# A change to a kernel

A Trainium2 kernel in raw Bass. Each change is traced through the code before it is run; then its result is given, and at the end why.

## The inputs

The reference program's inputs, by name, type and shape:

~~~text
L0_attn_x: float32 [1, 2048, 512]
L0_attn_ln1_g: float32 [512]
L0_attn_ln1_b: float32 [512]
L0_attn_ln2_g: float32 [512]
L0_attn_ln2_b: float32 [512]
L0_attn_tm_g: float32 [512]
L0_attn_tm_b: float32 [512]
L0_attn_time_decay: float32 [512]
L0_attn_time_first: float32 [512]
L0_attn_Wk: float32 [512, 512]
L0_attn_Wv: float32 [512, 512]
L0_attn_Wr: float32 [512, 512]
L0_attn_Wo: float32 [512, 512]
L0_attn_bo: float32 [512]
L0_attn_cm_g: float32 [512]
L0_attn_cm_b: float32 [512]
L0_attn_Wck: float32 [512, 2048]
L0_attn_Wcv: float32 [2048, 512]
L0_attn_Wcr: float32 [512, 512]
L0_ffn_gate_w: float32 [512, 32]
L0_ffn_e_bias: float32 [32]
L0_ffn_Wu: float32 [32, 512, 256]
L0_ffn_Wd: float32 [32, 256, 512]
L0_ffn_Wsu: float32 [512, 1024]
L0_ffn_Wsd: float32 [1024, 512]
~~~

## The kernel

This version passes the check below. Parts that the changes do not touch are left out, as marked.

~~~python
import concourse.bass as bass
from concourse import mybir
from contextlib import ExitStack
F = mybir.dt.float32
R = mybir.dt.float32r
HALF = mybir.dt.float16
I32 = mybir.dt.int32
U32 = mybir.dt.uint32
ALU = mybir.AluOpType
ACT = mybir.ActivationFunctionType
AX = mybir.AxisListType.X
P = 128
T, H = 2048, 512
NT = T // P
# ... lines 15 to 17 left out
C = H // P
# ... lines 19 to 22 left out
E, EI, TOPK, GROUPS = 32, 256, 4, 4
ROUTE_SCALE = 2.5
EPS_OUT, EPS_IN = 1e-5, 1e-12
SLOT_TILES = T * TOPK // P + E
GROUP = 12
GROUP_MUL, GROUP_SHIFT = (1 << 17) // GROUP + 1, 17
PACK = 6
OWNER_BITS = 5
assert E == 1 << OWNER_BITS and SLOT_TILES % GROUP == 0 and GROUP % 4 == 0
assert all(n * GROUP_MUL >> GROUP_SHIFT == n // GROUP and n * GROUP_MUL < 1 << 24 for n in range(SLOT_TILES))
KB = 1024
SBUF0 = 16512
class Steps:
    def __init__(self, engine, sem, base=0):
        self.engine, self.sem, self.base, self.k = engine, sem, base, 0
    def do(self, instruction):
        self.k += 1
        instruction.then_inc(self.sem, 1)
        return self.k
    def sync(self, apart=False):
        (wait_apart if apart else type(self.engine).wait_ge)(self.engine, self.sem, self.base + self.k)
def wait_apart(engine, sem, value):
    engine.wait_ge(sem, value)
    engine.nop(nofuse=True)
def program(nc, a, out, scratch):
    ctx = ExitStack()
    sem_names = {}
    def sem(name):
        if name not in sem_names:
            sem_names[name] = ctx.enter_context(nc.semaphore(name))
        return sem_names[name]
    def at(name, shape, dt, kb):
        return nc.alloc_sbuf_tensor_at(name, shape, dt, offset=SBUF0 + int(kb * KB))
# ... lines 56 to 66 stand in the diff
        onesq = at("onesq", [P, P], F, 201)
        sbc = at("sbc", [P, H], F, 201.5)
        tf = at("tf", [P, C], F, 203.5)
        omtf = at("omtf", [P, C], F, 203.53125)
        ages = at("ages", [P, NT], F, 203.5625)
        mean0 = at("mean0", [P, NT], F, 203.625)
        rstd0 = at("rstd0", [P, NT], F, 203.6875)
        zrow = at("zrow", [P, H], HALF, 203.75)
        nsc = at("nsc", [P, 16, BT], F, 204.75)
        nsci = at("nsci", [P, 2, BT], I32, 205)
        bns = at("bns", [P, BT, 6], F, 205.0625)
        bna = at("bna", [P, BT, 2], F, 205.1875)
        tri = at("tri", [P, P], F, 205.25)
        wck = [at(f"wck_{s}", [P, C, CI], R, 32 * n) for n, s in enumerate(("hi", "lo"))]
        wcr = [at(f"wcr_{s}", [P, C, H], R, 64 + 8 * n) for n, s in enumerate(("hi", "lo"))]
        g1b = at("g1b", [P, 4, H], F, 80)
        tdb = at("tdb", [P, H], F, 88)
        bob = at("bob", [P, H], F, 205.75)
        xb = at("xb", [P, BT, H], F, 92)
        x1 = at("x1", [P, BT, H], F, 100)
        xln = at("xln", [P, BT, H], F, 108)
        dec = at("dec", [P, BT, H], F, 116)
        xlnT = at("xlnT", [P, C, BLK + 1], F, 124)
        mx = at("mx", [P, C, BLK], F, 132.25)
        mixT = [at(f"mixT_{s}", [P, C, BLK], R, 140.25 + 8 * n) for n, s in enumerate(("hi", "lo"))]
        zo = at("zo", [P, 2, H], F, 156.25)
        wr = [at(f"wr_{s}", [P, C, H], R, 160.25 + 8 * n) for n, s in enumerate(("hi", "lo"))]
        raw = at("raw", [P, C * H], F, 176.25)
        stage = at("stage", [P, C, 2, H], R, 184.25)
# ... lines 96 to 104 left out
        hb = at("hb", [P, BT, H], F, 128)
# ... lines 106 to 111 left out
        gwf = at("gwf", [P, C, E], F, 181.5)
        sgT = at("sgT", [E, BLK], F, 182)
        tmp = at("tmp", [P, BT, H], F, 186)
        scores = at("scores", [P, NT, E], F, 194)
        wsu = [at(f"wsu_{s}", [P, C, SI], R, 16 * n) for n, s in enumerate(("hi", "lo"))]
        wsd = [at(f"wsd_{s}", [P, NSI, H], R, 32 + 16 * n) for n, s in enumerate(("hi", "lo"))]
        hTb = at("hTb", [P, 2, 2, C, BLK], R, 64)
        so = at("so", [P, BT, H], F, 112)
        raw3 = [at("raw3a", [P, 2, C * 2 * P], F, 120), at("raw3b", [P, 2, C * 2 * P], F, 96)]
        big = [at(f"big{n}", [P, NT, E], F, kb) for n, kb in enumerate((186, 188, 190, 192, 196, 198))]
        cmp4 = at("cmp4", [P, E, E], F, 186)
        hot_p = at("hot_p", [P, 2, NT, P], HALF, 172.5)
        hot_q = at("hot_q", [P, 2, NT, SLOT_TILES], HALF, 152.5)
        iota_p = at("iota_p", [P, P], F, 180.5)
        iota_q = at("iota_q", [P, SLOT_TILES], F, 181)
        token = at("token", [P, NT], F, 181.375)
        four = at("four", [P, NT], F, 181.4375)
        before = at("before", [P, GROUPS, GROUPS], F, 181.5)
        top8 = at("top8", [P, NT, 8], F, 181.5625)
        ebias = at("ebias", [P, E], F, 182.0625)
        small = at("small", [P, 8, NT * GROUPS], F, 182.1875)
        smi = at("smi", [P, 2, NT * GROUPS], I32, 184.1875)
        slot_i = at("slot_i", [P, TOPK, NT], I32, 184.6875)
        share = at("share", [P, NT, E], F, 158.5)
        ends_i = at("ends_i", [P, E], I32, 185.1875)
        owner_i = at("owner_i", [P, SLOT_TILES], I32, 185.3125)
        passes_i = at("passes_i", [P, 2], I32, 185.6875)
        ids = at("ids", [P, SLOT_TILES], I32, 206.0)
        rows_i = at("rows_i", [P, SLOT_TILES], I32, 206.5)
        spare = at("spare", [P, SLOT_TILES], F, 207)
        hot_f = at("hot_f", [P, NT, SLOT_TILES], HALF, 96)
# ... lines 143 to 149 stand in the diff
        yo = at("yo", [P, YRING, H], F, 14)
        wds = at("wds", [P, 2, 2, EI // P * H], R, 34)
        idc = at("idc", [P, GROUP + 4], I32, 103.5)
        idy = at("idy", [P, GROUP], I32, 103.625)
        last = [at(f"last{n}", [P, 8, NT // 8 * H], F, kb) for n, kb in enumerate((104, 64))]
        bank = [ctx.enter_context(nc.psum_tensor(f"bank{i}", [P, 512], F)) for i in range(8)]
        block = ctx.enter_context(nc.Block())
        RSQRT_STEPS = 3 + 9
        def rsqrt(dve, st, v, y):
            half, t = nsci[:, 0], nsc[:, 15]
            st.do(nc.vector.tensor_scalar(half, v.bitcast(I32), 1, None, ALU.logical_shift_right))
            st.sync()
            st.do(nc.vector.tensor_scalar(nsci[:, 1], half, -1.0, float(0x5F3759DF), ALU.mult, ALU.add))
            st.sync()
            st.do(nc.vector.tensor_copy(y, nsci[:, 1].bitcast(F)))
            for _ in range(3):
                st.sync()
                st.do(nc.vector.scalar_tensor_tensor(out=t, in0=y, scalar=-0.5, in1=y, op0=ALU.mult, op1=ALU.mult))
                st.sync()
                st.do(nc.vector.tensor_tensor(t, t, v, ALU.mult))
                st.sync()
                st.do(nc.vector.scalar_tensor_tensor(out=y, in0=t, scalar=1.5, in1=y, op0=ALU.add, op1=ALU.mult))
            st.sync()
        STATS_STEPS = 2 * BT + 1
        NORM_A = STATS_STEPS + 2 * RSQRT_STEPS + 6
        NORM_B = STATS_STEPS + RSQRT_STEPS + 3 * BT - 1
        S1 = NORM_A + NORM_B
        def stats(dve, st, src, eps):
            for j in range(BT):
                st.do(nc.vector.bn_stats(bns[:, j], src[:, j]))
            st.sync(apart=True)
            for j in range(BT):
                st.do(nc.vector.bn_aggr(bna[:, j], bns[:, j]))
            st.sync()
            st.do(nc.vector.tensor_scalar(nsc[:, 1], bna[:, :, 1], eps, None, ALU.add))
            st.sync()
        def dve_norms_a(dve, b):
# ... lines 187 to 189 left out
            rsqrt(dve, st, nsc[:, 1], nsc[:, 2])
            mean_b, rstd_b = mean0[:, bass.ds(b * BT, BT)], rstd0[:, bass.ds(b * BT, BT)]
            st.do(nc.vector.tensor_scalar(mean_b, bna[:, :, 0], 1.0, None, ALU.mult))
            st.do(nc.vector.tensor_scalar(rstd_b, nsc[:, 2], 1.0, None, ALU.mult))
            st.do(nc.vector.tensor_tensor(nsc[:, 3], nsc[:, 2], nsc[:, 2], ALU.mult))
            st.sync()
            st.do(nc.vector.tensor_tensor(nsc[:, 3], nsc[:, 3], bna[:, :, 1], ALU.mult))
            st.sync()
            st.do(nc.vector.tensor_scalar(nsc[:, 3], nsc[:, 3], EPS_IN, None, ALU.add))
            st.sync()
            rsqrt(dve, st, nsc[:, 3], nsc[:, 4])
            st.do(nc.vector.tensor_tensor(nsc[:, 4], nsc[:, 4], nsc[:, 2], ALU.mult))
            st.sync()
            assert st.k == NORM_A, (st.k, NORM_A)
        def dve_norms_b(dve, b):
            st = Steps(dve, sem("s1_dve"), b * S1 + NORM_A)
            for j in range(BT):
                i = nc.vector.scalar_tensor_tensor(out=x1[:, j], in0=xb[:, j], scalar=bna[:, j, 0:1],
# ... lines 208 to 210 left out
            for j in range(BT):
                st.do(nc.vector.scalar_tensor_tensor(out=x1[:, j], in0=x1[:, j], scalar=nsc[:, 4, j:j + 1],
# ... lines 213 to 215 left out
            rsqrt(dve, st, nsc[:, 1], nsc[:, 2])
            for j in range(BT):
                st.do(nc.vector.scalar_tensor_tensor(out=x1[:, j], in0=x1[:, j], scalar=bna[:, j, 0:1],
# ... lines 219 to 221 left out
            for j in range(BT):
                nc.vector.scalar_tensor_tensor(out=xln[:, j], in0=x1[:, j], scalar=nsc[:, 2, j:j + 1],
# ... lines 224 to 313 left out
        def stage1_gpsimd(pool):
# ... lines 315 to 322 left out
            nc.gpsimd.iota(ages[:], [[-P, NT]], base=T - 1, channel_multiplier=-1,
# ... lines 324 to 373 left out
                for c in range(C):
                    i = nc.tensor.matmul(bank[4][:, h:h + 1], pv[:, c, h * P:(h + 1) * P], onesq[:, 0:1],
                                         start=c == 0, stop=c == C - 1)
            i.then_inc(sem("vm_in"), 1)
        def pe_row(pe):
            pe.wait_ge(sem("vmb_in"), C)
            pe.wait_ge(sem("wo_in"), 16)
            for h in range(C):
                i = nc.tensor.matmul(bank[5][:], vmb[:, h], wo[:, h], start=h == 0, stop=h == C - 1)
            i.then_inc(sem("srow_in"), 1)
        def stage1_tensor(pe):
            pe.sem_inc(sem("m_done"), 1)
            pe.wait_ge(sem("cst"), 5)
            for c in range(C):
                nc.tensor.matmul(bank[c][:], zrow[:, 0:P], zrow[:], start=True, stop=False)
            with pe.Fori(0, NB - 1) as b:
                pe_block1(pe, b)
            pe_block1(pe, NB - 1, last=True)
        def split_product(dst, lhs, rhs, n):
            parts = [(0, 0), (0, 1), (1, 0)]
            for c in range(n):
                for k, (l, r) in enumerate(parts):
                    i = nc.tensor.matmul(dst, lhs(l, c), rhs(r, c), start=c == 0 and k == 0,
                                         stop=c == n - 1 and k == 2)
            return i
        def vec(name):
            return a[name].partition_broadcast(P)
        x_rows = a["L0_attn_x"][0].rearrange("(b j p) d -> b p j d", j=BT, p=P)
        wck_rows = a["L0_attn_Wck"].rearrange("(c p) n -> c p n", p=P)
# ... lines 403 to 408 stand in the diff
                sp.dma_start(g1b[:, n], vec(f"L0_attn_{v}")).then_inc(sem("par_in"), 16)
            sp.dma_start(tdb[:], vec("L0_attn_time_decay")).then_inc(sem("par_in"), 16)
            sp.dma_start(bob[:], vec("L0_attn_bo")).then_inc(sem("par_in"), 16)
            sp.dma_start(tf[:], a["L0_attn_time_first"].rearrange("(c p) -> p c", p=P),
                         allow_slow_non_contiguous=True).then_inc(sem("par_in"), 16)
            sp.dma_start(raw[:].rearrange("p (c n) -> p c n", c=C), square("L0_attn_Wr")).then_inc(sem("raw_in"), 16)
            for name, credit in (("x_free", 1), ("xt_free", 1), ("xt_in", 2), ("z_free", 2), ("zo_st0", 16),
                                 ("zo_st1", 16), ("wst", 16)):
                sp.sem_inc(sem(name), credit)
            sp.wait_ge(sem("wlo"), 1)
            sp.dma_start(raw[:], wck_rows[0]).then_inc(sem("raw_in"), 16)
            sync_tokens(sp, 1)
            with sp.Fori(0, NB - 2) as b:
                sync_block1(sp, b, tokens=True)
            sync_block1(sp, NB - 2)
            sync_block1(sp, NB - 1, last=True)
        def sync_tokens(sp, b):
            wait_apart(sp, sem("x_free"), b + 1)
            sp.dma_start(xb[:], x_rows[bass.ds(b, 1)].rearrange("a p j d -> p (a j) d")).then_inc(sem("x_in"), 16)
        def sync_block1(sp, b, tokens=False, last=False):
            wait_apart(sp, sem("wlo"), 2 * b + 2)
            sp.dma_start(raw[:].rearrange("p (c n) -> p c n", c=C),
                         wcv_rows[bass.ds(b, 1)].rearrange("a p c n -> p (a c) n")).then_inc(sem("raw_in"), 16)
            if tokens:
                sync_tokens(sp, b + 2)
            if last:
                sync_squares(sp)
            wait_apart(sp, sem("wlo"), 2 * b + 3)
            if not last:
                sp.dma_start(raw[:], wck_rows[bass.ds(b + 1, 1)].rearrange("a p n -> p (a n)")).then_inc(sem("raw_in"), 16)
            if last:
                store_wcv(sp, b)
                sync_ahead(sp)
            for j in range(BT):
                wait_apart(sp, sem("z_free"), b * BT + j + 3)
                sp.dma_start(z_d[bass.ds((b * BT + j) * P, P)], zo[:, j % 2]).then_inc(sem(f"zo_st{j % 2}"), 16)
                if j == 1 and not last:
                    store_wcv(sp, b)
        def store_wcv(sp, b):
            sp.dma_start(wcv_d[bass.ds(b * C, C)].rearrange("c p m -> p c m"),
                         stage[:].bitcast(F).rearrange("p c s n -> p c (s n)")).then_inc(sem("wst"), 16)
        def sync_squares(sp):
            sp.wait_ge(sem("xln_in"), NB * BT)
            sp.dma_start(wv[:], square("L0_attn_Wv")).then_inc(sem("wv_in"), 16)
            sp.wait_ge(sem("dec_in"), NB * BT)
            sp.dma_start(wo[:], square("L0_attn_Wo")).then_inc(sem("wo_in"), 16)
        def sync_ahead(sp):
            sp.wait_ge(sem("m_fin"), 1)
            sp.dma_start(f1[:, 0], x_rows[0]).then_inc(sem("x2_in"), 16)
            sp.wait_ge(sem("xt_free"), NB + 1)
            sp.wait_ge(sem("zo_st0"), 32 + 16)
            sp.wait_ge(sem("zo_st1"), 32 + 16)
            sp.dma_start(f2[:], z_rows[0]).then_inc(sem("zl_in"), 16)
            sp.dma_start(raw[:].rearrange("p (c n) -> p c n", c=C), square("L0_attn_Wcr")).then_inc(sem("raw_in"), 16)
            for n, v in enumerate(("ln2_g", "ln2_b", "cm_g", "cm_b")):
                sp.dma_start(g2b[:, n], vec(f"L0_attn_{v}")).then_inc(sem("par2_in"), 16)
            sp.wait_ge(sem("x2_in"), 16)
# ... lines 466 to 471 stand in the diff
            st = Steps(dve, sem("front_dve"), b * FRONT)
            wait_apart(dve, sem("x2_in"), 16 * b + 16)
            if not isinstance(b, int):
                wait_apart(dve, sem("ht_st"), 16 * C * (b - 1) + 16)
                wait_apart(dve, sem("lg_in"), b - 1)
            for j in range(BT):
                st.do(nc.vector.tensor_scalar(tmp[:, j], xx(b, j), mean0[:, bass.ds(b * BT + j, 1)],
                                              rstd0[:, bass.ds(b * BT + j, 1)], ALU.subtract, ALU.mult))
            return st
        def dve_front(dve, b, st=None):
            if st is None:
                st = dve_front_x(dve, b)
            for j in range(BT):
                dve.wait_ge(sem("zs_in"), b * BT + j + 1)
                st.do(nc.vector.tensor_tensor(f2[:, j], f2[:, j], sbc[:], ALU.mult))
            st.sync()
            for j in range(BT):
                st.do(nc.vector.tensor_tensor(f2[:, j], f2[:, j], tmp[:, j], ALU.add))
            st.sync()
            for j in range(BT):
                st.do(nc.vector.tensor_tensor(xx(b, j), xx(b, j), f2[:, j], ALU.add))
            for n in (0, 2):
                stats(dve, st, f2, EPS_IN)
                rsqrt(dve, st, nsc[:, 1], nsc[:, 2])
                for j in range(BT):
                    st.do(nc.vector.scalar_tensor_tensor(out=f2[:, j], in0=f2[:, j], scalar=bna[:, j, 0:1],
                                                         in1=g2b[:, n], op0=ALU.subtract, op1=ALU.mult))
                st.sync()
                for j in range(BT):
                    i = nc.vector.scalar_tensor_tensor(out=f2[:, j], in0=f2[:, j], scalar=nsc[:, 2, j:j + 1],
                                                       in1=g2b[:, n + 1], op0=ALU.mult, op1=ALU.add)
                    st.do(i) if n == 0 else i.then_inc(sem("xc_in"), 1)
                if n == 0:
                    st.sync()
            dve.wait_ge(sem("xc_in"), b * BT + BT)
            assert st.k == FRONT, (st.k, FRONT)
        def dve_lo_xc(dve, b):
            for c in range(C):
                dve.wait_ge(sem("hiT_in"), b * C + c + 1)
                nc.vector.tensor_tensor(xcT[1][:, c, 1:BLK + 1], bank[6 + c % 2][:], xcT[0][:, c, 1:BLK + 1],
                                        ALU.subtract).then_inc(sem("loT_in"), 1)
        def dve_tail_a(dve, b):
            dve.wait_ge(sem("vc_done"), 2 + NCI * (b + 1))
            dve.wait_ge(sem("h_st"), 16 * b + 16)
            for j in range(BT):
                nc.vector.tensor_tensor(hb[:, j], rc[:, j], bank[j][:], ALU.mult).then_inc(sem("u_in"), 1)
        def dve_tail_b(dve, b):
            st = Steps(dve, sem("tail_dve"), b * TAIL)
            dve.wait_ge(sem("u_in"), 4 + b * BT + BT)
            for j in range(BT):
                nc.vector.tensor_tensor(xx(b, j), xx(b, j), hb[:, j], ALU.add).then_inc(sem("xp_in"), 1)
            wait_apart(dve, sem("xp_in"), b * BT + BT)
# ... lines 524 to 530 stand in the diff
        def dve_lo_h(dve, b):
            for c in range(C):
                dve.wait_ge(sem("hiTH_in"), b * C + c + 1)
                nc.vector.tensor_tensor(hT[c][:, 1], bank[6 + c % 2][:], hT[c][:, 0],
                                        ALU.subtract).then_inc(sem("loTH_in"), 1)
        def stage2_vector(dve, front):
            dve.wait_ge(sem("par2_in"), 16 * 4)
            dve_front(dve, 0, front)
            dve.wait_ge(sem("z_in"), NB * BT)
            for s in range(2):
                nc.vector.memset(xcT[s][:, :, 0:1].bitcast(F), 0.0).then_inc(sem("carry2"), 1)
            dve_lo_xc(dve, 0)
            dve.wait_ge(sem("gwhi"), 1)
            nc.vector.tensor_tensor(gw[1][:], gwf[:], gw[0][:], ALU.subtract).then_inc(sem("gwlo"), 1)
            dve_front(dve, 1)
            with dve.Fori(1, NB - 1) as b:
                dve_lo_xc(dve, b)
                dve_tail_a(dve, b - 1)
                dve_tail_b(dve, b - 1)
                dve_lo_h(dve, b - 1)
                dve_front(dve, b + 1)
            dve_lo_xc(dve, NB - 1)
            dve_tail_a(dve, NB - 2)
            dve_tail_b(dve, NB - 2)
            dve_lo_h(dve, NB - 2)
            lo3(dve, nc.vector, *ORDER3[:3])
            dve_tail_a(dve, NB - 1)
            lo3(dve, nc.vector, ORDER3[3])
            dve_tail_b(dve, NB - 1)
# ... lines 560 to 580 left out
        def act_inner(act, n, i, router=None):
            act.wait_ge(sem("kc_in"), n + 1)
            act.wait_ge(sem("klo_in"), n + 1)
            nc.scalar.activation(ra[:, i % 2], bank[4 + i % 2][:], ACT.Relu).then_inc(sem("kc_free"), 1)
# ... lines 585 to 619 left out
        def stage2_scalar(act):
            act.wait_ge(sem("gwf_in"), 16)
            nc.scalar.activation(gw[0][:], gwf[:], ACT.Copy).then_inc(sem("gwhi"), 1)
# ... lines 623 to 652 left out
        def pe_turn_norm(pe, b, c):
            if c >= 2:
                pe.wait_ge(sem("loTH_in"), 8 + b * C + c - 1)
            for j in range(BT):
                m = nc.tensor.transpose(bank[6 + c % 2][:, j * P:(j + 1) * P], hb[:, j, c * P:(c + 1) * P], ident[:])
# ... lines 658 to 726 left out
        def sp_tail2(sp, b):
# ... lines 728 to 731 left out
            sp.dma_start(h_rows[bass.ds(b, 1)].rearrange("a p j d -> p (a j) d"), hb[:]).then_inc(sem("h_st"), 16)
# ... lines 733 to 737 left out
        def sp_block2(sp, b, first=False, last=False):
            def ring(i):
                n = b * NCI + i
                if not (first and i < 4):
                    wait_apart(sp, sem("vc_done"), n - 1)
                sp.dma_start(vring[:, i % 4].bitcast(F), wcv_d[i]).then_inc(sem(f"vr_in{i % 4}"), 16)
            if not last:
                wait_apart(sp, sem("trT_in"), b * C + C)
                sp.dma_start(f2[:], z_rows[bass.ds(b + 1, 1)].rearrange("a p j d -> p (a j) d")).then_inc(sem("zl_in"), 16)
            for i in range(4):
                ring(i)
            if not first:
                sp_tail2(sp, b - 1)
                if not last:
                    wait_apart(sp, sem("xp_st"), 16 * b)
                    sp.dma_start(f1[:, bass.ds((b + 1) & 1, 1)].rearrange("p a j d -> p (a j) d"),
                                 x_rows[bass.ds(b + 1, 1)].rearrange("a p j d -> p (a j) d")).then_inc(sem("x2_in"), 16)
            ring(4)
            if not first:
                sp_hT(sp, b - 1)
            for i in range(5, NCI):
                ring(i)
        def stage2_sync(sp):
            for name, credit in (("u_in", 4), ("h_st", 16), ("kc_free", 2), ("klo_in", 2), ("vc_done", 2),
                                 ("loTH_in", 8), ("ht_st", 16),
                                 ("bs_st", 16), ("xt4", 2), ("u4", 2), ("r4", 2), ("at4", 2), ("al4", 2),
                                 ("d4", 2), ("y4", 2)):
                sp.sem_inc(sem(name), credit)
            sp.wait_ge(sem("cst"), 5)
            for n in range(2):
                for u in range(2):
# ... lines 769 to 775 stand in the diff
            sp.wait_ge(sem("wst"), 16 * NB + 16)
            sp_block2(sp, 0, first=True)
            with sp.Fori(1, NB - 1) as b:
                sp_block2(sp, b)
            sp_block2(sp, NB - 1, last=True)
        N3 = NB * NCI
        BETWEEN_AT = 2
        def pe_block3(pe, b, router=False, between=None):
            pe.wait_ge(sem("hb_in"), 16 * b + 16)
            def down(i):
                if i == 0:
                    if b == 0:
                        pe.wait_ge(sem("u_in"), NB * BT + 4)
                    else:
                        pe.wait_ge(sem("sh_in"), b * BT)
                pe.wait_ge(sem(f"wsd_lo{i // 4}"), i % 4 // 2 + 1)
                pe_inner_down(pe, N3 + b * NSI + i, i, NSI - 1, lambda s: wsd[s][:, i])
            rhs = lambda s, c: hTb[:, bass.ds(b & 1, 1), s, c].rearrange("p a t -> p (a t)")
            def up(i):
                pe.wait_ge(sem(f"wsu_lo{i // 4}"), i % 4 // 2 + 1)
                pe_inner_up(pe, N3 + b * NSI + i, i, wsu, rhs)
            for i in range(NSI):
                pe_inner(pe, NB - 1, i, N3 + b * NSI + i, up, down, router, NB * BT)
                if i == BETWEEN_AT and between:
                    between(pe)
            down(NSI - 2)
            down(NSI - 1)
        def pe_counts(pe):
            pe.wait_ge(sem("sel_in"), 1)
# ... lines 805 to 824 left out
        def act_hi3(act, *parts):
            for which, k in parts:
                act.wait_ge(sem(f"raw3_in{k % 2}"), 32 * (k // 2) + 32)
# ... lines 828 to 852 left out
                act_block3(act, b)
        def pool_numbers(pool):
            pool.wait_ge(sem("sc_in"), NB)
            nc.gpsimd.iota(iota_p[:], [[1, P]], base=0, channel_multiplier=0, allow_small_or_imprecise_dtypes=True)
            nc.gpsimd.iota(iota_q[:], [[1, SLOT_TILES]], base=0, channel_multiplier=0, allow_small_or_imprecise_dtypes=True)
            nc.gpsimd.iota(token[:], [[P, NT]], base=1, channel_multiplier=1, allow_small_or_imprecise_dtypes=True)
            nc.gpsimd.iota(four[:], [[TOPK, NT]], base=0, channel_multiplier=0, allow_small_or_imprecise_dtypes=True)
            nc.gpsimd.iota(spare[:], [[0, SLOT_TILES // 2], [P, 2]], base=T + 1, channel_multiplier=1,
                           allow_small_or_imprecise_dtypes=True)
            nc.gpsimd.memset(before[:], 1.0).then_inc(sem("num_in"), 1)
            pool.wait_ge(sem("num_in"), 1)
            nc.gpsimd.affine_select(out=before[:], in_=before[:], compare_op=ALU.is_gt, fill=0.0, base=0,
                                    pattern=[[1, GROUPS], [-1, GROUPS]], channel_multiplier=0).then_inc(sem("num_in"), 1)
        def pool_block3(pool, b, first=False, last=False):
            for i in range(NSI):
                pool_inner(pool, N3 + b * NSI + i, i)
                if first and i < 4:
                    lo3(pool, nc.gpsimd, ORDER3[4 + i])
                if first and i == TH_AT + 2:
                    pool_numbers(pool)
            if last:
                first_gathers(pool)
        def stage3_gpsimd(pool):
            pool_block3(pool, 0, first=True)
            with pool.Fori(1, NB - 1) as b:
                pool_block3(pool, b)
            pool_block3(pool, NB - 1, last=True)
        def sp_raw3(sp, k):
            if k >= 2:
# ... lines 882 to 894 stand in the diff
            sp.dma_start(wd4[:, s].rearrange("p (c n) -> p c n", n=H),
                         wd_rows[bass.ds(e, 1)].rearrange("a p c i -> p (a c) i")).then_inc(sem(f"w4_in{s}"), 16)
        def landed(sp, r, s):
            wait_apart(sp, sem(f"w4_in{s}"), 32 * r + 32)
            sp.sem_inc(sem("win"), 1)
        def first_experts(sp):
            sp.wait_ge(sem("wsu_lo1"), 2)
            sp.wait_ge(sem("wsd_lo1"), 2)
            sp.wait_ge(sem("lg_in"), NB)
            for s in range(4):
                load(sp, s, s)
        def stage3_sync(sp):
            sp.wait_ge(sem("trT_in"), NB * C)
            sp_raw3(sp, 0)
            sp_raw3(sp, 1)
            sp.wait_ge(sem("ht_st"), 16 * C + 16)
            sp.wait_ge(sem("rcp_in"), NB * BT)
            sp_hTb(sp, 0)
            sp_raw3(sp, 2)
            sp_raw3(sp, 3)
            sp.wait_ge(sem("hb_in"), 16)
            sp.wait_ge(sem("vc_done"), 2 + N3)
            sp_hTb(sp, 1)
            sp_tail2(sp, NB - 1)
            sp_hT(sp, NB - 1)
            sp.wait_ge(sem("sc_in"), NB)
            sp.dma_start(ebias[:], a["L0_ffn_e_bias"].partition_broadcast(P)).then_inc(sem("eb_in"), 16)
            for b in range(NB):
                if b + 2 < NB:
                    sp.wait_ge(sem("kc_in"), N3 + (b + 1) * NSI)
                    sp.wait_ge(sem("hb_in"), 16 * (b + 2))
                    if b + 2 == NB - 1:
                        sp.wait_ge(sem("ht_st"), 16 * C * NB + 16)
                    sp_hTb(sp, b + 2)
                if b == 1:
                    first_experts(sp)
# ... lines 931 to 937 stand in the diff
                sp.wait_ge(sem("sh_in"), (b + 1) * BT)
                sp.dma_start(shx_rows[b], so[:]).then_inc(sem("bs_st"), 16)
        def routing_vector(dve):
            st = Steps(dve, sem("route"))
            v = nc.vector
            def run(instruction):
                st.do(instruction)
                st.sync()
            tt = lambda o, x, y, op: run(v.tensor_tensor(o, x, y, op))
            dve.wait_ge(sem("eb_in"), 16)
            dve.wait_ge(sem("num_in"), 2)
            sfc, wa, wb, sel, wc, wd = (m[:] for m in big)
            sc = scores[:]
            per_tile = lambda m: m.unsqueeze(2).to_broadcast([P, NT, E])
            tt(sfc, sc, ebias[:].unsqueeze(1).to_broadcast([P, NT, E]), ALU.add)
            g8 = sfc.rearrange("p n (g k) -> p (n g) k", k=8)
            hi, lo = (m.rearrange("p n e -> p (n e)")[:, 0:256].rearrange("p (g k) -> p g k", k=4) for m in (wa, wb))
            t, u = (m.rearrange("p n e -> p (n e)")[:, 256:384].rearrange("p (g k) -> p g k", k=2) for m in (wa, wb))
            tt(hi, g8[:, :, 0:4], g8[:, :, 4:8], ALU.max)
            tt(lo, g8[:, :, 0:4], g8[:, :, 4:8], ALU.min)
            for w in (2, 1):
                a0, a1, b0, b1 = hi[:, :, 0:w], hi[:, :, w:2 * w], lo[:, :, 0:w], lo[:, :, w:2 * w]
                tt(t[:, :, 0:w], a0, a1, ALU.min)
                tt(u[:, :, 0:w], b0, b1, ALU.max)
                tt(a0, a0, a1, ALU.max)
                tt(b0, t[:, :, 0:w], u[:, :, 0:w], ALU.max)
            gs = small[:, 0].rearrange("p (n g) -> p n g", g=GROUPS)
            tt(gs, hi[:, :, 0].rearrange("p (n g) -> p n g", g=GROUPS), lo[:, :, 0].rearrange("p (n g) -> p n g", g=GROUPS), ALU.add)
            shape4 = [P, NT, GROUPS, GROUPS]
# ... lines 967 to 1003 left out
            v.tensor_scalar(share[:], wa, ROUTE_SCALE, None, ALU.mult).then_inc(sem("share_in"), 1)
# ... lines 1005 to 1096 left out
        def x_count(i, t):
            return 16 * (GROUP // XRING) * i + 16 * (t // XRING) + 16
# ... lines 1099 to 1102 left out
        def stage4_tensor(pe):
            def tin(i, t, u):
                s = t % XRING
                pe.wait_ge(sem(f"xg_in{s}"), x_count(i, t))
                pe.wait_ge(sem("xt4"), GROUP * i + t + 1)
                for c in range(C):
                    m = nc.tensor.transpose(bank[u][:, c * P:(c + 1) * P], xg[s][:, c * P:(c + 1) * P], ident[:])
                m.then_inc(sem("t4"), 1)
            def up(g, u, e):
                pe.wait_ge(sem("win"), e + 1)
                pe.wait_ge(sem("xt4"), g + 3)
                pe.wait_ge(sem("r4"), g + 1)
                for c in range(C):
                    m = nc.tensor.matmul(bank[2 + u][:, 0:EI], xT4[:, u, c * P:(c + 1) * P],
                                         slot_of(wu4[:, :, c * EI:(c + 1) * EI], e), start=c == 0, stop=c == C - 1)
                m.then_inc(sem("u4"), 1)
            def turn(g, u):
                pe.wait_ge(sem("s4"), g + 1)
                pe.wait_ge(sem("al4"), g + 1)
                for c in range(EI // P):
                    m = nc.tensor.transpose(bank[4 + u][:, c * P:(c + 1) * P], a4[:, u, c * P:(c + 1) * P], ident[:])
                m.then_inc(sem("at4"), 1)
            def down(g, u):
# ... lines 1126 to 1128 left out
                split_product(bank[6 + u][:], lambda s, c: aT4[:, u, s, c * P:(c + 1) * P],
                              lambda s, c: wds[:, u, s, c * H:(c + 1) * H], EI // P).then_inc(sem("d4"), 1)
            def step(i, t, u, e):
                g = GROUP * i + t
                up(g, u, e)
                tin(i, t + 1, 1 - u)
                down(g - 1, 1 - u)
                turn(g, u)
            pe.wait_ge(sem("sh_in"), NB * BT)
            pe.wait_ge(sem("owner_in"), 1)
            passes = passes_of(pe)
            tin(0, 0, 0)
            up(0, 0, first_owners(pe, 1)[0])
            tin(0, 1, 1)
            turn(0, 0)
            with pe.Fori(0, PASSES - 1) as i, pe.If(i < passes):
                for k, e in owners(pe, GROUP * i + 1):
                    step(i, 1 + k, (1 + k) % 2, e)
            rest = GROUP * passes
            last = rest + GROUP - 1
            for k, e in owners(pe, rest + 1, GROUP - 1):
                if k < GROUP - 2:
                    step(passes, 1 + k, (1 + k) % 2, e)
            up(last, 1, e)
            down(last - 1, 0)
            turn(last, 1)
            down(last, 1)
        def stage4_scalar(act):
            def x_in(g, u):
                act.wait_ge(sem("t4"), g + 1)
                act.wait_ge(sem("u4"), g + 1)
                nc.scalar.activation(xT4[:, u], bank[u][:], ACT.Copy).then_inc(sem("xt4"), 1)
# ... lines 1161 to 1167 stand in the diff
                nc.scalar.activation(aT4[:, u, 0], bank[4 + u][:, 0:EI], ACT.Copy).then_inc(sem("ah4"), 1)
            def w_hi(g, u, e):
                act.wait_ge(sem("d4"), g + 1)
                wait_apart(act, sem("win"), e + 1)
                nc.scalar.activation(wds[:, u, 0], slot_of(wd4, e), ACT.Copy).then_inc(sem("wh4"), 1)
            def take_y(i, t, u, e, first=False):
                g = GROUP * i + t
                act.wait_ge(sem("d4"), g + 3)
                if not first:
                    act.wait_ge(sem(f"y_st{u}"), (g - u) * 8 - 8 * YRING + 16)
                nc.scalar.activation(yo[:, t % YRING], bank[6 + u][:], ACT.Copy,
                                     scale=xg[t % XRING][:, bass.ds(H + e, 1)]).then_inc(sem("y4"), 1)
            def step(i, t, before, e, more=True, first=False):
                g, u = GROUP * i + t, t % 2
                a_hi(g - 1, 1 - u)
                w_hi(g, u, e)
                relu(g, u)
                if more:
                    x_in(g + 1, 1 - u)
                take_y(i, t - 1, 1 - u, before, first)
            act.wait_ge(sem("vc_done"), 2 + N4)
            act.wait_ge(sem("owner_in"), 1)
            passes = passes_of(act)
            early = first_owners(act, YRING + 1)
            w_hi(0, 0, early[0])
            x_in(0, 0)
            relu(0, 0)
            x_in(1, 1)
            for t in range(1, YRING + 1):
# ... lines 1197 to 1205 left out
        def stage4_vector(dve):
            def square4(g, u):
                dve.wait_ge(sem("r4"), g + 3)
                nc.vector.tensor_tensor(a4[:, u], a4[:, u], a4[:, u], ALU.mult).then_inc(sem("s4"), 1)
            def a_lo(g, u):
                dve.wait_ge(sem("ah4"), g + 1)
                nc.vector.tensor_tensor(aT4[:, u, 1], bank[4 + u][:, 0:EI], aT4[:, u, 0],
                                        ALU.subtract).then_inc(sem("al4"), 1)
            def w_lo(g, u, e):
                dve.wait_ge(sem("wh4"), g + 1)
                nc.vector.tensor_tensor(wds[:, u, 1], slot_of(wd4, e), wds[:, u, 0], ALU.subtract).then_inc(sem("wl4"), 1)
            def step(g, u, e):
                a_lo(g - 1, 1 - u)
                square4(g, u)
                w_lo(g, u, e)
            dve.wait_ge(sem("owner_in"), 1)
            passes = passes_of(dve)
            w_lo(0, 0, first_owners(dve, 1)[0])
            square4(0, 0)
            with dve.Fori(0, PASSES - 1) as i, dve.If(i < passes):
                for k, e in owners(dve, GROUP * i + 1):
                    step(GROUP * i + 1 + k, (1 + k) % 2, e)
            rest = GROUP * passes
            last = rest + GROUP - 1
            for k, e in owners(dve, rest + 1, GROUP - 1):
                step(rest + 1 + k, (1 + k) % 2, e)
            a_lo(last, 1)
        HALF_PASS = GROUP // 2
        def gather(pool, t, col):
            pool.indirect_dma_start(out=xg[t % XRING][:], out_offset=None, in_=h_d,
                                    in_offset=bass.IndirectOffsetOnAxis(ap=idc[:, col:col + 1].bitcast(U32), axis=0)
                                    ).then_inc(sem(f"xg_in{t % XRING}"), 16)
        def first_gathers(pool):
            pool.wait_ge(sem("ids_in"), 1)
            nc.gpsimd.tensor_copy(idc[:, GROUP:GROUP + 4], ids[:, 0:4]).then_inc(sem("idc_in"), 1)
# ... lines 1241 to 1247 stand in the diff
            def add_rows(i, k):
                g = GROUP * i + k
                wait_apart(pool, sem("y4"), g + 3)
                u = k % 2
                if not isinstance(g, int) or g > 1:
                    wait_apart(pool, sem(f"y_st{u}"), (g - u) * 8)
                pool.indirect_dma_start(out=(res_d, shx_d)[u], out_offset=bass.IndirectOffsetOnAxis(ap=idy[:, k:k + 1].bitcast(U32), axis=0),
                                        in_=yo[:, k % YRING], in_offset=None, compute_op=ALU.add).then_inc(sem(f"y_st{u}"), 16)
            def fetch(i, k):
                wait_apart(pool, sem("y4"), GROUP * i + k + 4 - XRING + 3)
                gather(pool, k + 4, k)
            def slab(tile, of, name, at, n, first, counted):
                nc.gpsimd.tensor_copy(tile[:, at:at + n], of[:, bass.ds(first, n)]).then_inc(sem(name), 1)
                wait_apart(pool, sem(name), counted)
            def second_half(i, n):
                for s in range(XRING):
                    wait_apart(pool, sem(f"xg_in{s}"), x_count(i, s))
                slab(idc, ids, "idc_in", HALF_PASS, n, GROUP * i + 4 + HALF_PASS, 2 * i + 3)
                slab(idy, rows_i, "idy_in", HALF_PASS, HALF_PASS, GROUP * i + HALF_PASS, 2 * i + 2)
            def next_first_half(i):
                for t in range(4, 4 + HALF_PASS):
                    wait_apart(pool, sem(f"xg_in{t % XRING}"), x_count(i, t))
                slab(idc, ids, "idc_in", 0, HALF_PASS, GROUP * i + GROUP + 4, 2 * i + 4)
                slab(idy, rows_i, "idy_in", 0, HALF_PASS, GROUP * i + GROUP, 2 * i + 3)
            def whole_pass(i):
                for k in range(GROUP):
                    if k == HALF_PASS - 1:
                        second_half(i, HALF_PASS)
                    if k == HALF_PASS + 2:
# ... lines 1277 to 1309 left out
        def stage5_sync(sp):
# ... lines 1311 to 1313 left out
            for n in range(PARTS):
                for to, rows in zip(last, (res_d, shx_d)):
                    sp.dma_start(to[:, n], part_rows(rows[0:T])[:, n]).then_inc(sem(f"last_in{n}"), 16)
# ... lines 1317 to 1358 left out
def kernel(**inputs):
# ... lines 1360 to 1369 left out
    out = nc.dram_tensor("out", (1, T, H), _mybir.dt.float32, kind="ExternalOutput").ap()
# ... lines 1371 to 1373 left out
~~~

## The check

Each version is built for the chip and then run in the instruction-level simulator with its race detector on. The run must end, and the outputs must be finite and agree with the reference within bounds. A version can fail by a data race, a semaphore race, a deadlock, NaN or inf, wrong values, a read of memory that it has not written, or a refusal by the build. The simulator fills memory that was never written with NaN and refuses most reads of bytes that still belong to an earlier tile.

## Change 1, to the kernel above

~~~diff
--- before.py
+++ after.py
@@ -56,11 +56,11 @@
     with ctx:
         z_d = scratch("z_d", [T, H])
         wcv_d = scratch("wcv_d", [NCI, P, 2 * H])
-        h_d = scratch("h_d", [T, H + E])
+        h_d = scratch("h_d", [T, H + 2 * E])
         hT_d = scratch("hT_d", [NB, P, 2, C, BLK])
         res_d, shx_d = (scratch(name, [T + 2 * P, H]) for name in ("res_d", "shx_d"))
         z_rows, xp_rows, h_rows = (m.rearrange("(b j p) d -> b p j d", j=BT, p=P) for m in (z_d, res_d[0:T], h_d[:, 0:H]))
-        share_rows = h_d[:, H:H + E].rearrange("(n p) e -> p n e", p=P)
+        share_rows = h_d[:, H:H + 2 * E].rearrange("(n p) (u e) -> p n u e", p=P, u=2)
         shx_rows = shx_d[0:T].rearrange("(b j p) d -> b p j d", j=BT, p=P)
         spare_rows = [m[T:T + 2 * P].rearrange("(n p) (u d) -> p n u d", p=P, u=2) for m in (res_d, shx_d)]
         ident = at("ident", [P, P], F, 200.5)
@@ -143,7 +143,7 @@
         wu4 = at("wu4", [P, 4, C * EI], F, 120)
         wd4 = at("wd4", [P, 4, EI // P * H], F, 136)
         XRING, YRING = 6, 4
-        xg = [at(f"xg{n}", [P, H + E], F, 2.125 * n + (96 if n < 3 else 64)) for n in range(XRING)]
+        xg = [at(f"xg{n}", [P, H + 2 * E], F, 2.25 * n + (96 if n < 3 else 64)) for n in range(XRING)]
         xT4 = at("xT4", [P, 2, C * P], F, 0)
         a4 = at("a4", [P, 2, EI], F, 8)
         aT4 = at("aT4", [P, 2, 2, EI], R, 10)
@@ -403,6 +403,8 @@
         wcv_rows = a["L0_attn_Wcv"].rearrange("(g c p) n -> g p c n", c=C, p=P)
         def square(name):
             return a[name].rearrange("(c p) n -> p c n", p=P)
+        def spread(name):
+            return a[name].rearrange("(p c) n -> p c n", p=P)
         def stage1_sync(sp):
             sp.dma_start(xb[:], x_rows[0]).then_inc(sem("x_in"), 16)
             for n, v in enumerate(("ln1_g", "ln1_b", "tm_g", "tm_b")):
@@ -466,6 +468,8 @@
             sp.dma_start(f1[:, 1], x_rows[1]).then_inc(sem("x2_in"), 16)
         TH_AT = 3
         FRONT, TAIL = 4 * BT + 2 * (STATS_STEPS + RSQRT_STEPS) + 3 * BT, STATS_STEPS + RSQRT_STEPS
+        def interleaved(m):
+            return m.rearrange("p (q c) -> p c q", c=C)
         def xx(b, j):
             return f1[:, bass.ds(b & 1, 1), j].rearrange("p a d -> p (a d)")
         def dve_front_x(dve, b):
@@ -524,7 +528,7 @@
             stats(dve, st, f1[:, bass.ds(b & 1, 1)].rearrange("p a j d -> p (a j) d"), EPS_OUT)
             rsqrt(dve, st, nsc[:, 1], nsc[:, 2])
             for j in range(BT):
-                nc.vector.tensor_scalar(hb[:, j], xx(b, j), bna[:, j, 0:1], nsc[:, 2, j:j + 1],
+                nc.vector.tensor_scalar(hb[:, j].rearrange("p (c q) -> p c q", c=C), interleaved(xx(b, j)), bna[:, j, 0:1], nsc[:, 2, j:j + 1],
                                         ALU.subtract, ALU.mult).then_inc(sem("h_in"), 1)
             dve.wait_ge(sem("h_in"), b * BT + BT)
             assert st.k == TAIL, (st.k, TAIL)
@@ -769,7 +773,7 @@
                     for rows in spare_rows:
                         sp.dma_start(rows[:, n, u], zrow[:].bitcast(F)).then_inc(sem("spare_st"), 16)
             sp.wait_ge(sem("wlo"), 2 * NB + 2)
-            sp.dma_start(gwf[:], square("L0_ffn_gate_w")).then_inc(sem("gwf_in"), 16)
+            sp.dma_start(gwf[:], spread("L0_ffn_gate_w")).then_inc(sem("gwf_in"), 16)
             sp.wait_ge(sem("zo_st0"), 32 * NB + 16)
             sp.wait_ge(sem("zo_st1"), 32 * NB + 16)
             sp.wait_ge(sem("sbc_in"), 1)
@@ -882,13 +886,13 @@
                 sp.wait_ge(sem("wsu_lo0"), k - 1)
                 sp.wait_ge(sem("wsd_lo0"), k - 1)
             sp.dma_start(raw3[k % 2][:, 0].rearrange("p (c n) -> p c n", c=C),
-                         square("L0_ffn_Wsu")[:, :, 2 * k * P:2 * (k + 1) * P]).then_inc(sem(f"raw3_in{k % 2}"), 16)
+                         spread("L0_ffn_Wsu")[:, :, 2 * k * P:2 * (k + 1) * P]).then_inc(sem(f"raw3_in{k % 2}"), 16)
             sp.dma_start(raw3[k % 2][:, 1].rearrange("p (c n) -> p c n", c=2),
                          square("L0_ffn_Wsd")[:, 2 * k:2 * k + 2]).then_inc(sem(f"raw3_in{k % 2}"), 16)
         def sp_hTb(sp, b):
             sp.dma_start(hTb[:, b % 2].bitcast(F), hT_d[b]).then_inc(sem("hb_in"), 16)
-        wu_rows = a["L0_ffn_Wu"].rearrange("e (c p) i -> e p c i", p=P)
-        wd_rows = a["L0_ffn_Wd"].rearrange("e (c p) i -> e p c i", p=P)
+        wu_rows = a["L0_ffn_Wu"].rearrange("e (p c) i -> e p c i", p=P)
+        wd_rows = a["L0_ffn_Wd"].rearrange("e (p c) i -> e p c i", p=P)
         def load(sp, e, s):
             sp.dma_start(wu4[:, s].rearrange("p (c n) -> p c n", c=C),
                          wu_rows[bass.ds(e, 1)].rearrange("a p c i -> p (a c) i")).then_inc(sem(f"w4_in{s}"), 16)
@@ -931,7 +935,8 @@
                 if b == 1:
                     sp.wait_ge(sem("share_in"), 1)
                     sp.wait_ge(sem("h_st"), 16 * NB + 16)
-                    sp.dma_start(share_rows, share[:]).then_inc(sem("share_st"), 16)
+                    for u in range(2):
+                        sp.dma_start(share_rows[:, :, u], share[:]).then_inc(sem("share_st"), 16)
                 if b == 2:
                     for s in range(3):
                         landed(sp, 0, s)
@@ -1161,7 +1166,8 @@
             def relu(g, u):
                 act.wait_ge(sem("u4"), g + 3)
                 act.wait_ge(sem("at4"), g + 1)
-                nc.scalar.activation(a4[:, u], bank[2 + u][:, 0:EI], ACT.Relu).then_inc(sem("r4"), 1)
+                nc.scalar.activation(a4[:, u].rearrange("t (c p) -> t c p", p=P),
+                                     bank[2 + u][:, 0:EI].rearrange("t (p c) -> t c p", p=P), ACT.Relu).then_inc(sem("r4"), 1)
             def a_hi(g, u):
                 act.wait_ge(sem("at4"), g + 3)
                 act.wait_ge(sem("d4"), g + 1)
@@ -1241,7 +1247,7 @@
             nc.gpsimd.tensor_copy(idc[:, 0:HALF_PASS], ids[:, 4:4 + HALF_PASS]).then_inc(sem("idc_in"), 1)
             wait_apart(pool, sem("idc_in"), 2)
             pool.wait_ge(sem("h_st"), 16 * NB + 16)
-            pool.wait_ge(sem("share_st"), 16)
+            pool.wait_ge(sem("share_st"), 32)
             gather(pool, 0, GROUP)
             gather(pool, 1, GROUP + 1)
         def stage4_gpsimd(pool):
~~~

### Trace

1. Hunks in order.
   - (a) `h_d` grows from [2048, 544] to [2048, 576]. `share_rows` becomes a [p, n, u, e] view of columns 512..575.
   - (b) The `xg` tiles grow to 576 floats at a 2.25 KB pitch.
   - (c) `spread` views rows as `(p c)`.
   - (d) `interleaved` views columns as `(q c) -> c q`.
   - (e) The normalised store into `hb` is permuted (semaphore `h_in`).
   - (f) `gwf` is loaded through `spread`.
   - (g) `Wsu` is loaded into `raw3` through `spread`, and `Wu` and `Wd` use `(p c)`.
   - (h) There are two share DMAs instead of one, on `share_st`.
   - (i) The relu in stage 4 reads `bank[2 + u]` with stride 2 and writes `a4[:, u]` in permuted order.
   - (j) The pool wait on `share_st` goes from 16 to 32.

2. Sizes. `xb` at 92 and `x1` at 100 with shape [P, BT, 512] F give BT = 4. `xlnT`, with 4 x (BLK+1) x 4 bytes from 124 up to `mx` at 132.25, gives BLK = 512. So NB = 4, NT = 16, C = 4, and `SLOT_TILES` = 64 + 32 = 96.

3. (a) Columns. `H:H + 2 * E` is 512..575, which split as (u e) with u = 2 gives e = 32. `share_rows[:, :, u]` is [128, 16, 32], the shape of `share[:]` ([P, NT, E]). The last dim is contiguous on both sides. `h_rows` takes `h_d[:, 0:H]` with row pitch 576. A gather reads whole rows of `h_d`, so are columns 544..575 ever unwritten? The loop `for u in range(2)` writes 512..543 and 544..575 for all (n p) = 2048 rows. Every byte of the row has a writer.

4. (h, j) Count on `share_st`. Printed increments are two DMAs of 16 each and no credit for this name appears in `stage2_sync`. The only printed wait is now 32. The Trainium skill's DMA page says that two DMAs sharing a semaphore make intermediate values ambiguous, because completions of the later one can fill the count of the earlier. A wait at 16 would therefore be unsafe. The wait at 32 is the full sum and cannot be met until both have landed. `h_st` is waited at 16 * 4 + 16 = 80, the credit plus four stores, so columns 0..511 have landed too. This closes for `first_gathers`. Later gathers sit on the same pool stream behind that wait.

5. (b) Placement. Width is 576 x 4 = 2304 B = 2.25 KB, equal to the pitch, so neighbours abut without overlap. `xg[0..2]` are at 96, 98.25 and 100.5, ending at 102.75. `idc` starts at 103.5. `xg[3..5]` are at 64 + 6.75 = 70.75, 73 and 75.25, ending at 77.5 (76.75 before). The new bytes are 102.375..102.75 and 76.75..77.5.

6. Who else uses those bytes? In the lower area `hTb` spans 64..96: slot 0 is 64..80 and slot 1 is 80..96. The last block b = 3 reads slot 1, so `xg[3..5]` touch only slot 0, as before, ending below 80. In the upper area `raw3b` covers 96..104, containing both the old and new extents. `hot_f` has 16 x 96 x 2 = 3072 B, 96..99, and meets `xg[0]` and `xg[1]` in both layouts. Its consumers precede `ids_in`, by the naming; the exact lines are left out.

7. `last[1]` at 64 has parts of 4 KB. `xg[3]` at 70.75..73 touches parts 1 and 2, as did 70.375..72.5. `xg[4]` lies in part 2. `xg[5]` at 75.25..77.5 touches parts 2 and 3, as did 74.625..76.75. The ordering pairs needed are the same. `last[0]` starts at 104, above 102.75. Stage 2 tensors at lines 96 to 104 and 106 to 111 are left out, so their extents cannot be compared. The printed stage 4 tensors `xT4` 0..4, `a4` 8..10, `aT4` 10..14, `yo` 14..22, `wds` 34..50, `wu4` 120..136 and `wd4` 136..152 are clear.

8. (d, e) The permuted `hb`. The output is `hb[:, j]` seen as [P, 4, 128]. The input is `xx(b, j)`, a contiguous run of 512, seen with c step 1 and q step 4, also [P, 4, 128]. So `hb[p, 128c + q] = norm(x[p, 4q + c])`. For c = 1, q = 0, position 128 holds feature 1. Both operands are fp32 in SBUF with dim 0 as partition. `f1` and `hb` are different tensors, so no in-place permutation arises. Does the residual also get permuted? `xx` is only read here. `dve_tail_a` writes `hb` as `rc * bank` in natural order and the add `xx(b, j), xx(b, j), hb[:, j]` uses that natural order. The `xp_in` wait follows it before the store into `hb`. The permutation therefore stays in the normalised value.

9. Does overwriting `hb` have changed timing? The `h_in` increments remain one per j, with the wait at b * 4 + 4 after them. The transpose input `hb[:, j, c * P:(c + 1) * P]` reads the same bytes. After it, partition q of chunk c holds feature 4q + c. The hi and lo parts in `hT[c]` are elementwise, so `hT_d` and `hTb` carry the same order.

10. (f, g) Consumers of that order. Router: `spread("L0_ffn_gate_w")` puts row 4p + c in partition p, chunk c, which matches. `gw[0]` and `gw[1]` are elementwise from `gwf`. Shared expert: `spread("L0_ffn_Wsu")[:, :, 256k:256(k+1)]` is [128, 4, 256], filling `raw3[k % 2][:, 0]` of 1024 floats. The contraction rows match. Its output features are not reordered, so `Wsd` staying with `square` is right.

11. Routed experts up. `tin` transposes `xg[s][:, c*P:(c+1)*P]`, giving partition q = feature 4q + c. `Wu` as `e (p c) i` with 512 rows gives c = 4 and row 4p + c. Both sides agree. The scale read `bass.ds(H + e, 1)` hits 512 + e, the first share copy, at most 543.

12. (i) The relu. The input `bank[2 + u][:, 0:256]` as (p c) with p = 128 gives c = 2. The view is [t, 2, 128] with inner step 2. The output view is [t, 2, 128] contiguous. So `a4[t, 128c + p]` is feature 2p + c. Is a strided PSUM read by ScalarE legal? The PSUM page allows any dtype at element-aligned addresses. 8-byte steps in fp32 qualify, and the run 0..255 stays in one 2 KiB bank. Output goes to SBUF.

13. Down. `square4` is elementwise. `turn` transposes each 128-wide chunk, so partition p, chunk c is feature 2p + c. `Wd` as `e (p c) i` with 256 rows gives row 2p + c in chunk c. `wds` is elementwise from `wd4`, and `split_product` pairs chunk c with chunk c. Outputs over H are in natural order, so the accumulate into `res_d` and `shx_d` agrees with `xx` and `so`. Waits `r4`, `s4`, `at4` and `al4` keep their counts.

14. Names. `spread` and `interleaved` are defined in `program`'s body beside `square` and `xx`, in scope for every user. `RSQRT_STEPS`, `FRONT`, `TAIL` and `st.k` are unaffected, since the changed `tensor_scalar` is outside `st.do`. The matmul contraction order changes only fp32 rounding. The selection in the router could move only on a near tie.

15. Weighing. Both permutations are consistent end to end, the wider row is fully written, and the share wait was raised with its increments. The riskiest access is the gather of columns 544..575, closed by `for u in range(2)` together with `pool.wait_ge(sem("share_st"), 32)`. What remains is an unseen tensor in the few hundred new bytes of `xg`, or an unseen reader of `hb` that expects natural order. The printed lines show neither. The forecast is that the version passes.

Verdict before the run: it passes the check (chance of passing: 88 in 100).

### Result

The version passed the check. It also gave the right result on a Trainium2 chip.

## Why change 1 passed

A near version produced NaN or inf:

~~~text
NonfiniteError: h_d has 4096 nan elements, 5.555555555555555% of the runs that the gather moves
~~~

From that version to this one:

~~~diff
--- before.py
+++ after.py
@@ -61,5 +61,5 @@
         res_d, shx_d = (scratch(name, [T + 2 * P, H]) for name in ("res_d", "shx_d"))
         z_rows, xp_rows, h_rows = (m.rearrange("(b j p) d -> b p j d", j=BT, p=P) for m in (z_d, res_d[0:T], h_d[:, 0:H]))
-        share_rows = h_d[:, H:H + E].rearrange("(n p) e -> p n e", p=P)
+        share_rows = h_d[:, H:H + 2 * E].rearrange("(n p) (u e) -> p n u e", p=P, u=2)
         shx_rows = shx_d[0:T].rearrange("(b j p) d -> b p j d", j=BT, p=P)
         spare_rows = [m[T:T + 2 * P].rearrange("(n p) (u d) -> p n u d", p=P, u=2) for m in (res_d, shx_d)]
@@ -936,5 +936,6 @@
                     sp.wait_ge(sem("share_in"), 1)
                     sp.wait_ge(sem("h_st"), 16 * NB + 16)
-                    sp.dma_start(share_rows, share[:]).then_inc(sem("share_st"), 16)
+                    for u in range(2):
+                        sp.dma_start(share_rows[:, :, u], share[:]).then_inc(sem("share_st"), 16)
                 if b == 2:
                     for s in range(3):
@@ -1247,5 +1248,5 @@
             wait_apart(pool, sem("idc_in"), 2)
             pool.wait_ge(sem("h_st"), 16 * NB + 16)
-            pool.wait_ge(sem("share_st"), 16)
+            pool.wait_ge(sem("share_st"), 32)
             gather(pool, 0, GROUP)
             gather(pool, 1, GROUP + 1)
~~~

The widened row is where this could most easily break. `h_d` is `[T, H + 2 * E]` = [2048, 576] and `xg` is `[P, H + 2 * E]`, so each gather moves all 576 columns. Columns 0 to 511 come from `h_rows`. The share view `h_d[:, H:H + 2 * E]`, split with `u=2`, and `for u in range(2)` write 512 to 543 and then 544 to 575. `pool.wait_ge(sem("share_st"), 32)` equals both DMAs' increments, so both have landed. The full-count rule is on the Trainium skill's DMA page.

The near version keeps 576 columns but writes only `h_d[:, H:H + E]`. The message fits exactly: one gather moves 128 x 576 = 73728 elements, the unwritten part is 128 x 32 = 4096, and 4096/73728 = 1/18 = 5.5556%. The deciding rule is the check's NaN fill, applied to everything the gather moves. Printed compute reads only columns 0 to 511 and `H + e`, at most 543, so harm from the near version on a chip is unlikely (not run).

The permutations also pair up: `interleaved` with `spread` on `gwf` and `Wsu` and with `(p c)` on `Wu`; the strided relu with `(p c)` on `Wd`. The shared down weights keep `square`, since the shared inner features are not reordered.

The trace in hindsight. The forecast was right, for the right cause. Step 3 decided it by asking whether columns 544..575 are ever unwritten and closing on `for u in range(2)`; the near version fails on exactly those columns. Step 4 adds the count of 32. Step 6 rested `hot_f` on naming ("Its consumers precede `ids_in`, by the naming"), step 7 left the extents of the omitted stage 2 tensors open, and step 9 relied on omitted lines for the copy of the high part of `hT` (its transpose and its low part are printed). The pass settles these for the simulator, and the right chip result agrees. Step 14's near-tie doubt over the router did not show with the tested inputs.

To carry over. When a DRAM row that a gather moves whole is widened, check that every added column has a writer, even one no compute reads, and, where the gather relies on a wait on the semaphore of the DMAs that write the added columns (here `share_st`), that the wait takes their full count.
